# A change to a kernel

A Trainium2 kernel in raw Bass. Each change is traced through the code before it is run; then its result is given, and at the end why.

## The inputs

From the reference program:

~~~python
kernel_name = 'mk_metaformer_d1_conv_nchw256_r2_0886f8'
~~~

The reference program's inputs, by name, type and shape:

~~~text
x: float32 [16, 128, 32, 32]
L0_conv_w_qkv: float32 [768, 128]
L0_conv_w_out: float32 [128, 256]
L0_conv_b_out: float32 [128]
L0_ffn_Wr: float32 [128, 8]
L0_ffn_br: float32 [8]
L0_ffn_W1: float32 [8, 128, 128]
L0_ffn_b1: float32 [8, 128]
L0_ffn_g1: float32 [8, 128]
L0_ffn_be1: float32 [8, 128]
L0_ffn_m1: float32 [8, 128]
L0_ffn_v1: float32 [8, 128]
L0_ffn_W2: float32 [8, 128, 128]
L0_ffn_b2: float32 [8, 128]
L0_ffn_g2: float32 [8, 128]
L0_ffn_be2: float32 [8, 128]
L0_ffn_m2: float32 [8, 128]
L0_ffn_v2: float32 [8, 128]
L0_ffn_Wo: float32 [8, 128, 128]
L0_ffn_bo: float32 [8, 128]
~~~

## The kernel

This version passes the check below. Parts that the changes do not touch are left out, as marked.

~~~python
from contextlib import ExitStack
import numpy as np
import concourse.bass as bass
from concourse import mybir
F32 = mybir.dt.float32
F32R = mybir.dt.float32r
ALU = mybir.AluOpType
ACT = mybir.ActivationFunctionType
AX = mybir.AxisListType
IMAGES, C, SIDE = 16, 128, 32
PIXELS = SIDE * SIDE
CHUNKS = PIXELS // 128
HEADS, HEAD_DIM = 8, 32
LATENT = HEADS * HEAD_DIM
EXPERTS, HIDDEN = 8, 128
BANK = 512
LN_C_EPS, LN_T_EPS, BN_EPS = 1e-6, 1e-5, 1e-3
G1, V1, B1, M1, BE1, G2, V2, B2, M2, BE2 = range(10)
S1, T1, S2 = range(3)
MINUS_HALF, BN_EPS_K, ONE_C, MINUS_ONE = range(4)
CONSTANTS = {MINUS_HALF: -0.5, BN_EPS_K: BN_EPS, ONE_C: 1.0 / C, MINUS_ONE: -1.0}
TWO_MEAN, DIFFERENCE, SQUARES, BETWEEN, MINUS_MEAN, WITHIN, VARIANCE = range(7)
SHIFT, RSTD = range(2)
# ... lines 24 to 27 left out
def at(t, n):
    return isinstance(t, int) and t == n
def metaformer_kernel(nc, x, w_qkv, w_out, b_out, Wr, br, W1, W2, Wo, small, bo, ident_in, heads_in, out):
# ... lines 31 to 42 left out
    with ExitStack() as ctx:
        def sb(name, shape, dt=F32):
            return ctx.enter_context(nc.sbuf_tensor(name, shape, dt))
        def sem(name):
            return ctx.enter_context(nc.semaphore(name))
        psum = ctx.enter_context(nc.psum_tensor("psum", [128, 8, BANK], F32))
# ... lines 49 to 52 left out
        ident = sb("ident", [128, 128])
# ... lines 54 to 56 left out
        bo_sb = sb("bo_sb", [EXPERTS, C])
        bo_full = sb("bo_full", [EXPERTS, C])
# ... lines 59 to 61 left out
        route_all = sb("route_all", [128, EXPERTS, PIXELS])
        def as_tokens(n):
            return route_all[:, n].rearrange("p (n c) -> p n c", n=CHUNKS)
        heads = sb("heads", [128, 128])
        wqkv_sb = sb("wqkv_sb", [128, 6, C])
        wout_sb = sb("wout_sb", [C, LATENT])
        bout_sb = sb("bout_sb", [C, 1])
        wkT_hi = sb("wkT_hi", [C, LATENT], F32R)
        wkT_lo = sb("wkT_lo", [C, LATENT], F32R)
        w_raw = sb("w_raw", [128, 3, EXPERTS, 128])
# ... lines 72 to 74 left out
        cols = sb("cols", [HIDDEN, 3, EXPERTS])
        minus_mean = sb("minus_mean", [128, 128])
        xT = sb("xT", [128, CHUNKS, C])
        x1T = sb("x1T", [128, CHUNKS, C])
        ln_wait = sb("ln_wait", [128, CHUNKS])
# ... lines 80 to 82 left out
        x_res = [sb(f"x_res{p}", [C, PIXELS]) for p in range(2)]
        sb("spacer", [128, 56])
        xn_hi = [sb(f"xn_hi{p}", [C, PIXELS], F32R) for p in range(2)]
        xn_lo = [sb(f"xn_lo{p}", [C, PIXELS], F32R) for p in range(2)]
        ek = [route_all[:, j] for j in (0, 1)]
        ekT = route_all[:, 2:4].rearrange("p e (n d) -> p (e n) d", d=LATENT)
        negmax = sb("negmax", [128, 2])
        rawmax = sb("rawmax", [128, 2, 2])
        sums = [sb(f"sums{p}", [128, 2]) for p in range(2)]
        rsum = sb("rsum", [128, 2])
        gT = sb("gT", [C, LATENT])
# ... lines 94 to 99 left out
        rows = sb("rows", [128, 2 * PIXELS])
# ... lines 101 to 103 left out
        p_tok, p_chan, p_k, p_e, p_g = banks(0, 2), banks(2, 2), banks(4, 2), banks(6, 1), banks(7, 1)
        k_out = [p_k, p_tok]
        p_late = banks(6, 2)
        e_out = [p_e, p_tok[:, 0:BANK], p_tok[:, BANK:PIXELS], p_e]
        ident_loaded, small_loaded = sem("ident_loaded"), sem("small_loaded")
# ... lines 109 to 115 stand in the diff
        res_loaded = [sem(f"res_loaded{p}") for p in range(2)]
        x1_stored = [sem(f"x1_stored{p}") for p in range(2)]
        rows_stored, rows_loaded = [sem(f"rows_stored{p}") for p in range(2)], sem("rows_loaded")
        rows_turned, rows_moved = sem("rows_turned"), sem("rows_moved")
# ... lines 120 to 126 stand in the diff
        k_done, tx_done, y_done = sem("k_done"), sem("tx_done"), sem("y_done")
        m_done, mx_done, e_done, g_done = sem("m_done"), sem("mx_done"), sem("e_done"), sem("g_done")
        x1t_done, last_turned = sem("x1t_done"), sem("last_turned")
        exp_done, m_hi_done = sem("exp_done"), sem("m_hi_done")
        e_moved, xn_hi_done = sem("e_moved"), sem("xn_hi_done")
        copy1_done, copy2_done = sem("copy1_done"), sem("copy2_done")
# ... lines 133 to 165 left out
        routeT = sb("routeT", [EXPERTS, PIXELS])
        route_rows = heads[0:EXPERTS * CHUNKS, :]
        bias_out = x1T[:].rearrange("p n c -> p (n c)")
        sb("spacer_experts", [128, 104])
        xs_in = [sb(f"xs_in{p}", [C, PIXELS]) for p in range(2)]
        xs_hi = [sb(f"xs_hi{p}", [C, PIXELS], F32R) for p in range(2)]
        xs_lo = [sb(f"xs_lo{p}", [C, PIXELS], F32R) for p in range(2)]
        h1_hi = [sb(f"h1_hi{p}", [HIDDEN, PIXELS], F32R) for p in range(2)]
        h1_lo = [sb(f"h1_lo{p}", [HIDDEN, PIXELS], F32R) for p in range(2)]
        z2_early = [sb(f"z2_early{p}", [HIDDEN, PIXELS])[:] for p in range(2)] + [
            t[:].rearrange("p n c -> p (n c)") for t in (feat, xn2T)]
        feat_most = sb("feat_most", [C, PIXELS])
        h2w = [w_raw[:, p].rearrange("p e h -> p (e h)") for p in range(3)] + [feat_most[:]]
        h2_hi = [sb(f"h2_hi{p}", [HIDDEN, PIXELS], F32R) for p in range(2)] + xn_hi
        h2_lo = [sb(f"h2_lo{p}", [HIDDEN, PIXELS], F32R) for p in range(2)] + xn_lo
        x_in = [route_all[:, 6], route_all[:, 7], z2_early[0], z2_early[1]]
        x_tokens = [xT[:], as_tokens(4), xs_in[1][:].rearrange("p (n c) -> p n c", c=C), as_tokens(5)]
        x1_tokens = [x1T[:], w_raw[:, 2]]
# ... lines 184 to 190 stand in the diff
        route_loaded = [sem(f"route_loaded{e}") for e in range(EXPERTS)]
        x1_loaded = [sem(f"x1_loaded{p}") for p in range(2)]
        out_stored = [sem(f"out_stored{p}") for p in range(2)]
# ... lines 194 to 200 left out
        t2_ready, wo_t2_done, bo_full_done = sem("t2_ready"), sem("wo_t2_done"), sem("bo_full_done")
# ... lines 202 to 204 left out
        def slots(engine, slot, begin=BRIDGED):
# ... lines 206 to 219 left out
        def _(sp):
            sp.dma_start(ident[:], ident_in).then_inc(ident_loaded, 16)
            sp.dma_start(x_in[0][:, 0:BANK], x[0][:, 0:BANK]).then_inc(x0_loaded, 16)
            sp.dma_start(x_in[0][:, BANK:PIXELS], x[0][:, BANK:PIXELS]).then_inc(in_loaded[0], 16)
# ... lines 224 to 230 stand in the diff
            sp.dma_start(wr_sb[:], Wr).then_inc(expert_w, 16)
            sp.dma_start(br_sb[:], br).then_inc(expert_w, 16)
            for k, w in enumerate((W1, W2, Wo)):
                sp.dma_start(w_raw[:, k], w.rearrange("e c h -> c e h")).then_inc(expert_w, 16)
            for u in (2, 3):
                sp.dma_start(x_in[u], x[u]).then_inc(in_loaded[u], 16)
            def load_rows(b):
                wait(sp, xs_made, b)
                sp.dma_start(rows[:].rearrange("p (k c) -> p k c", k=2),
                             rows_dram[b + 4].rearrange("o (k c) -> o k c", k=3)[:, 0:3:2, :].to_broadcast([128, 2, PIXELS])
# ... lines 241 to 244 left out
            def step(t, r, s, n, a, c, f, d):
                p = r % 2
                q = 1 - p
                store_rows(t, p)
                if a:
# ... lines 250 to 256 stand in the diff
                if not isinstance(t, int) or t >= 2:
                    sp.wait_ge(x1_stored[p], 8 * t - 8 * p)
                if not isinstance(t, int) or t + 4 < IMAGES:
                    sp.wait_ge(xn_lo_done, t + 1)
                    wait(sp, y_moved, t)
                    sp.dma_start(x_in[r], x[t + 4]).then_inc(in_loaded[r], 16)
# ... lines 263 to 269 stand in the diff
                    sp.wait_ge(rows_stored[1], stored_count(5, 1))
                    sp.wait_ge(x1_stored[1], 16)
                    sp.wait_ge(g_done, IMAGES - 1)
                    sp.dma_start(xs_in[1][:], x1_dram[1]).then_inc(xs_loaded[1], 16)
# ... lines 274 to 291 left out
            for e in (4, 3, 5, 6, 7):
                sp.dma_start(route_all[:, e, :], route_dram[e:e + 1, :].to_broadcast([128, PIXELS])).then_inc(route_loaded[e], 16)
# ... lines 294 to 298 left out
            def load(b, p):
                sp.wait_ge(xs_lo_done, b - 1)
                sp.wait_ge(xs_hi_done, b - 1)
                sp.dma_start(xs_in[p][:], x1_dram[b]).then_inc(xs_loaded[p], 16)
# ... lines 303 to 313 left out
            for n, px in enumerate(LAST_PIECES):
# ... lines 315 to 319 left out
        def _(pe):
            def step(t, r, s, n, a, c, f, d):
                p = r % 2
                q = 1 - p
# ... lines 324 to 336 stand in the diff
                    pe.wait_ge(w1_shifted, 1)
                    pe.wait_ge(cols_done, 1)
                    spread_scales(p_chan, S2)
# ... lines 340 to 342 left out
                if f:
                    pe.wait_ge(x1_done, t - 1)
                    turn(p_chan, lambda n: x_res[p][:, 128 * n:128 * (n + 1)]).then_inc(x1t_done, 1)
# ... lines 346 to 351 left out
                if c:
                    pe.wait_ge(y_moved, t)
                    for j in range(2):
                        mm = pe.matmul(p_g[:, 256:384], wqkv_sb[:, j, :], y_sb[:, j, :], start=j == 0, stop=j == 1)
                    mm.then_inc(m_done, 1)
# ... lines 357 to 360 left out
                if c:
                    pe.wait_ge(m_lo_done, t)
                    wait(pe, copy2_done, t - 1)
# ... lines 364 to 389 stand in the diff
                        mm = pe.matmul(p_g[32 * h:32 * (h + 1), 128 * j:128 * (j + 1)],
                                       gT[:, 128 * j + 32 * h:128 * j + 32 * (h + 1)],
                                       by_head[:, j, 128 * h:128 * (h + 1)], start=True, stop=True)
                mm.then_inc(y_done, 1)
            def add_m(q):
                for n in range(2):
                    px = slice(BANK * n, BANK * (n + 1))
                    pe.matmul(p_chan[:, px], mT_hi[:], xn_hi[q][:, px], start=True, stop=False)
                    pe.matmul(p_chan[:, px], mT_hi[:], xn_lo[q][:, px], start=False, stop=False)
                    mm = pe.matmul(p_chan[:, px], mT_lo[:], xn_hi[q][:, px], start=False, stop=True)
                mm.then_inc(mx_done, 1)
            def turn_rows(t, k, bank):
                pe.wait_ge(ln_done, t + 3)
                wait(pe, rows_moved, t + 1)
                if bank is p_e and not at(t, -1):
                    pe.wait_ge(e_moved, 4 * t + 4)
                pe.transpose(bank[0:3 * CHUNKS, 384:512],
                             norms[:, k].rearrange("p f k n -> p (f k n)")[:, CHUNKS:4 * CHUNKS], ident[:]).then_inc(rows_turned, 1)
            def keep_running(count):
                for _ in range(count):
                    pe.matmul(p_late[:, 0:128], minus_mean[:], minus_mean[:], start=True, stop=True)
            def spread_scales(dst, col):
                for e in range(EXPERTS):
                    mm = pe.transpose(dst[:, 128 * e:128 * (e + 1)], cols[:, col, e:e + 1].to_broadcast([128, 128]), ident[:])
# ... lines 414 to 423 stand in the diff
                pe.wait_ge(by_head_moved, 2)
                for e in range(EXPERTS):
                    mm = pe.matmul(p_g[0:EXPERTS, 256:384], t2_diag[:].rearrange("p e f -> p (e f)")[:, 8 * e:8 * (e + 1)],
                                   w_raw[:, 2, e, :], start=e == 0, stop=e == EXPERTS - 1)
                mm.then_inc(wo_t2_done, 1)
            def turn(dst, chunk):
                return turn_part(dst, 128, chunk)
            def turn_part(dst, rows, chunk, first=0, last=CHUNKS):
                for n in range(first, last):
                    mm = pe.transpose(dst[0:rows, 128 * n:128 * (n + 1)], chunk(n), ident[:])
                return mm
            def k_half(t, p, j):
                half = slice(128 * j, 128 * (j + 1))
                if j == 0:
                    if at(t, 0):
                        pe.wait_ge(xn0_lo_done, 1)
                        pe.wait_ge(copy1_done, 1)
                        pe.wait_ge(wk_moved, 1)
# ... lines 442 to 447 stand in the diff
                        pe.wait_ge(xn_lo_done, 1)
                    for w, xs in ((wkT_hi, xn_hi), (wkT_lo, xn_hi), (wkT_hi, xn_lo)):
                        mm = pe.matmul(k_out[j][:, px], w[:, half], xs[p][:, px],
                                       start=w is wkT_hi and xs is xn_hi, stop=xs is xn_lo)
                    mm.then_inc(k_done, 1)
            def turn_e(t, i):
# ... lines 454 to 458 left out
                for n in range(2):
                    chunk = 2 * i + n
                    for j in range(2):
                        mm = pe.transpose(e_out[i][:, 256 * n + 128 * j:256 * n + 128 * (j + 1)],
                                          ek[j][:, 128 * chunk:128 * (chunk + 1)], ident[:])
                mm.then_inc(e_done, 1)
            def add_g(t, r, i):
                pe.wait_ge(e_moved, 4 * t + i + 1)
                if at(t, 0) and i == 0:
                    pe.wait_ge(bo_full_done, 1)
                for n in range(2):
                    chunk = 2 * i + n
                    mm = pe.matmul(p_g[:, 0:LATENT], x_tokens[r][:, chunk, :], ekT[:, chunk, :],
                                   start=chunk == 0, stop=chunk == CHUNKS - 1)
                if i == 3:
                    mm.then_inc(g_done, 1)
            def layer(dst, which, e, hi, lo, first, last):
                for w, part in ((w_hi, hi), (w_lo, hi), (w_hi, lo)):
                    for n in range(2):
                        px = slice(BANK * n, BANK * (n + 1))
                        mm = pe.matmul(dst[:, px], w[:, which, e, :], part[:, px],
                                       start=first and w is w_hi and part is hi, stop=last and part is lo, skip_group_check=True)
                return mm
            def half_layer1(dst, s, n):
                px = slice(BANK * n, BANK * (n + 1))
                for w, part in ((w_hi, xs_hi[0]), (w_lo, xs_hi[0]), (w_hi, xs_lo[0])):
                    mm = pe.matmul(dst[:, px], w[:, 0, s, :], part[:, px], start=w is w_hi and part is xs_hi[0],
                                   stop=part is xs_lo[0], skip_group_check=True)
                return mm
            def half_layer2(n):
                px = slice(BANK * n, BANK * (n + 1))
                for w, part in ((w_hi, h1_hi[0]), (w_lo, h1_hi[0]), (w_hi, h1_lo[0])):
                    mm = pe.matmul(z2[:, px], w[:, 1, 0, :], part[:, px], start=w is w_hi and part is h1_hi[0],
                                   stop=part is h1_lo[0], skip_group_check=True)
                return mm
# ... lines 494 to 511 left out
            def layer3(s, k, image):
# ... lines 513 to 519 left out
                if isinstance(s, int) and s == SLOTS - 1 + L3_LAG:
                    for n in range(2):
                        px = slice(BANK * n, BANK * (n + 1))
                        pe.wait_ge(last_low_done, n + 1)
                        for w, part in ((w_hi, h2_hi), (w_lo, h2_hi), (w_hi, h2_lo)):
                            mm = pe.matmul(y[:, px], w[:, 2, e, :], part[r][:, px], start=False, stop=part is h2_lo,
                                           skip_group_check=True)
                        mm.then_inc(l3_done, 1)
# ... lines 528 to 530 left out
            keep_running(6)
            pe.wait_ge(ident_loaded, 16)
            pe.wait_ge(x0_loaded, 16)
            turn_part(p_k, 128, lambda n: x_in[0][:, 128 * n:128 * (n + 1)], 0, 4).then_inc(x0_turned, 1)
# ... lines 535 to 545 stand in the diff
            mm.then_inc(wkT_done, 1)
            pe.wait_ge(ln_done, 1)
# ... lines 548 to 555 stand in the diff
            pe.wait_ge(g_moved, IMAGES)
            heads_out()
            pe.wait_ge(x1_done, IMAGES - 1)
            half_layer1(p_k, 1, 0)
            half_layer1(p_k, 1, 1).then_inc(l1_done, 1)
            pe.wait_ge(y_moved, IMAGES)
            turn_rows(IMAGES, 0, p_g)
            for j in range(2):
                mm = pe.matmul(p_g[:, 256:384], wqkv_sb[:, j, :], y_sb[:, j, :], start=j == 0, stop=j == 1)
            mm.then_inc(m_done, 1)
# ... lines 566 to 571 left out
            turn(p_late, lambda n: x_res[1][:, 128 * n:128 * (n + 1)]).then_inc(x1t_done, 1)
            layer2(1, 1)
            pe.wait_ge(copy2_done, IMAGES)
            turn_rows(IMAGES + 1, 1, p_g)
# ... lines 576 to 578 left out
            turn(p_chan, lambda n: feat[:, n, :]).then_inc(turned, 1)
            pe.wait_ge(rows_moved, IMAGES + 3)
            layer1_into(p_late, 3)
# ... lines 582 to 586 left out
            turn(p_chan, lambda n: xn2T[:, n, :]).then_inc(last_turned, 1)
# ... lines 588 to 591 left out
            for n in range(CHUNKS):
                mm = pe.matmul(p_late[:, EXPERTS * n:EXPERTS * (n + 1)], featT[:, 128 * n:128 * (n + 1)], wr_sb[:], start=True, stop=True)
            mm.then_inc(logits_done, 1)
            turn_rows(IMAGES + 2, 2, p_g)
            layer2(3, 3)
            pe.wait_ge(route_done, 1)
            pe.transpose(p_chan[0:EXPERTS * CHUNKS, 0:128], route[:].rearrange("p e n -> p (e n)"), ident[:]).then_inc(routeT_done, 1)
            pe.wait_ge(rows_moved, IMAGES + 4)
            turn(p_late, lambda n: route[:, 0, n:n + 1].to_broadcast([128, 128])).then_inc(spread, 1)
            pe.wait_ge(h1_lo_done, 5)
            turn(p_k, lambda n: route[:, 1, n:n + 1].to_broadcast([128, 128])).then_inc(spread, 1)
            pe.wait_ge(z2_moved, EARLY)
            turn(p_tok, lambda n: route[:, 2, n:n + 1].to_broadcast([128, 128])).then_inc(spread, 1)
# ... lines 605 to 607 left out
            for n in range(2):
                mm = pe.matmul(y[:, BANK * n:BANK * (n + 1)], bo_full[:], routeT[:, BANK * n:BANK * (n + 1)], start=True, stop=True)
            mm.then_inc(bias_done, 1)
            pe.wait_ge(spread_moved[0], 1)
            layer1_into(p_late, 5)
# ... lines 613 to 627 left out
        def _(act):
            def expert_weights_high(k):
                nc.scalar.copy(w_hi[:, k].rearrange("p e h -> p (e h)"),
                               w_raw[:, k].rearrange("p e h -> p (e h)")).then_inc(w_hi_done, 1)
            def step(t, r, s, n, a, c, f, d):
                p = r % 2
                q = 1 - p
                if c:
                    act.wait_ge(g_done, t)
                    wait(act, y_done, t - 1)
                    nc.scalar.copy(gT[:], p_g[:, 0:LATENT]).then_inc(g_moved, 1)
                    move_rows(t, p, p_e)
                exp_half(t, p, 0)
                if at(t, 0):
# ... lines 642 to 648 stand in the diff
                    wait(act, norm2_last, t - 3)
                    if at(t, 3):
                        act.wait_ge(w_split, 1)
                    nc.scalar.copy(x1_tokens[p], p_chan.rearrange("p (n c) -> p n c", c=C)).then_inc(copy2_done, 1)
                if c:
                    act.wait_ge(m_done, t)
                    wait(act, mx_done, t - 1)
                    nc.scalar.copy(mT_hi[:], p_g[:, 256:384]).then_inc(m_hi_done, 1)
                move_e(t, r, 0)
                move_e(t, r, 1)
                if s and not at(t, 0):
                    copy_x(t + 3, (r + 3) % 4)
# ... lines 661 to 669 left out
                if at(t, 0):
                    high_part(t, (r + 1) % 4, q)
                    copy_x(3, 3)
                    act.wait_ge(expert_w, 6 * 16)
# ... lines 674 to 682 left out
            def copy_x(u, k, src=p_k):
                act.wait_ge(tx_done, u + 1)
                nc.scalar.copy(x_tokens[k], src.rearrange("p (n c) -> p n c", c=C)).then_inc(copy1_done, 1)
            def high_part(t, k, q):
                act.wait_ge(x_scaled, t + 1)
                wait(act, mx_done, t)
                nc.scalar.copy(xn_hi[q][:], x_in[k]).then_inc(xn_hi_done, 1)
            def norm2_high(image, q):
                act.wait_ge(ln_done, image + 6)
                act.wait_ge(feat_done, image)
                k = (image + 3) % 4
                for n in range(norm2_split(image)):
# ... lines 695 to 709 stand in the diff
                    act.wait_ge(rows_stored[q], stored_count(index, q) - 16)
                nc.scalar.activation(rows_out[q][:], bank[0:3 * CHUNKS, 384:512], ACT.Identity,
                                     bias=row_bias[:, 0:1]).then_inc(rows_moved, 1)
            def first_xs_high(b):
                act.wait_ge(xs_made, b + 1)
                nc.scalar.copy(xs_hi[b][:], xs_in[b][:]).then_inc(xs_hi_done, 1)
            def move_e(t, r, i):
# ... lines 717 to 720 left out
                for n in range(2):
                    chunk = 2 * i + n
                    ins = nc.scalar.activation(ekT[:, chunk, :], e_out[i][:, LATENT * n:LATENT * (n + 1)], ACT.Identity,
                                               scale=norms[:, (r + 2) % 4, RSTD, 0, chunk:chunk + 1])
                ins.then_inc(e_moved, 1)
# ... lines 726 to 738 left out
            def z2_out(s):
                act.wait_ge(l2_done, s + 1)
                nc.scalar.copy(z2_early[s], z2).then_inc(z2_moved, 1)
            def keep_spread(e, src):
# ... lines 743 to 745 left out
                nc.scalar.copy(route_all[:, e, :], src).then_inc(spread_moved[e], 1)
            def h2_high(s, k):
                r = k % RING
                act.wait_ge(h2w_done, s + 2 if at(s, EARLY - 1) else s + 1)
                wait(act, l3_done, s - RING + 1)
                nc.scalar.copy(h2_hi[r][:], h2w[r]).then_inc(h2_hi_done, 1)
            act.wait_ge(x0_turned, 1)
# ... lines 753 to 768 stand in the diff
            nc.scalar.copy(gT[:], p_g[:, 0:LATENT]).then_inc(g_moved, 1)
            move_rows(IMAGES, 0, p_e)
            act.wait_ge(x1t_done, IMAGES - 1)
            act.wait_ge(norm2_first, IMAGES - 3 - SHARED)
            act.wait_ge(norm2_last, IMAGES - 3)
            nc.scalar.copy(x1T[:], p_tok).then_inc(copy2_done, 1)
            act.wait_ge(m_done, IMAGES)
            move_rows(IMAGES + 1, 1, p_g)
            act.wait_ge(mx_done, IMAGES - 1)
            nc.scalar.copy(mT_hi[:], p_g[:, 256:384]).then_inc(m_hi_done, 1)
# ... lines 779 to 781 left out
            nc.scalar.copy(xT[:], p_late).then_inc(copy2_done, 1)
            z2_out(1)
            move_rows(IMAGES + 2, 0, p_g)
            h1_high(2, 2)
            act.wait_ge(turned, 1)
            nc.scalar.mul(feat_most[:], p_chan, 1.0 / IMAGES).then_inc(feat_most_moved, 1)
            act.wait_ge(ln_done, IMAGES + 5)
            act.wait_ge(feat_done, IMAGES - 1)
            for n in range(norm2_split(IMAGES - 1), MIDDLE):
                ins = nc.scalar.activation(xn2T[:, n, :], xT[:, n, :], ACT.Identity,
                                           bias=norms[:, 2, SHIFT, 1, n:n + 1], scale=norms[:, 2, RSTD, 1, n:n + 1])
            ins.then_inc(norm2_middle, 1)
# ... lines 794 to 799 left out
            move_rows(IMAGES + 3, 1, p_g)
            act.wait_ge(routeT_done, 1)
            nc.scalar.copy(route_rows, p_chan[0:EXPERTS * CHUNKS, 0:128]).then_inc(routeT_moved, 1)
            z2_out(3)
            keep_spread(2, p_tok)
            h2_high(0, 0)
            keep_spread(0, p_late)
# ... lines 807 to 809 left out
            nc.scalar.copy(bias_out, y).then_inc(bias_moved, 1)
# ... lines 811 to 814 left out
            def slot(s, k, image):
# ... lines 816 to 819 left out
                if k % EXPERTS == 4 and exists(s + EXPERTS):
# ... lines 821 to 823 left out
                    nc.scalar.copy(xs_hi[p][:], xs_in[p][:]).then_inc(xs_hi_done, 1)
            slots(act, slot)
        @block.vector
        def _(dve):
            flat = [w_raw[:, k].rearrange("p e h -> p (e h)") for k in range(3)]
            def step(t, r, s, n, a, c, f, d):
# ... lines 830 to 833 left out
                if c:
# ... lines 835 to 837 left out
                    dve.wait_ge(y_done, t)
                    wait(dve, m_done, t - 1)
                    for j in range(2):
# ... lines 841 to 846 stand in the diff
                if at(t, 1):
                    scale_weights(1)
# ... lines 849 to 856 stand in the diff
                if c:
                    dve.wait_ge(m_hi_done, t)
                    nc.vector.tensor_tensor(mT_lo[:], p_g[:, 256:384], mT_hi[:].bitcast(F32), ALU.subtract).then_inc(m_lo_done, 1)
# ... lines 860 to 863 left out
                if c:
                    dve.wait_ge(mx_done, t)
                    dve.wait_ge(res_loaded[q], 8 * t + (0 if q else 8))
                    nc.vector.scalar_tensor_tensor(out=x_res[q][:], in0=p_chan, scalar=bout_sb[:, 0:1], in1=x_res[q][:],
                                                   op0=ALU.add, op1=ALU.add).then_inc(x1_done, 1)
                if a:
                    dve.wait_ge(xn_hi_done, t + 2)
                    nc.vector.tensor_tensor(xn_lo[q][:], x_in[(r + 1) % 4], xn_hi[q][:].bitcast(F32), ALU.subtract).then_inc(xn_lo_done, 1)
# ... lines 872 to 877 left out
            def scale_first(half):
                px = slice(BANK * half, BANK * (half + 1))
                dve.wait_ge(r0_spread, half + 1)
                nc.vector.tensor_tensor(x_in[0][:, px], x_in[0][:, px], p_tok[:, px], ALU.mult).then_inc(x0_scaled, 1)
            def centre(k, n, order):
                nc.vector.tensor_reduce(w_mean[:, k:k + n], wqkv_sb[:, k:k + n, :], AX.X, ALU.add).then_inc(mean_done, 1)
                dve.wait_ge(mean_done, 2 * order + 1)
                nc.vector.tensor_scalar(w_mean[:, k:k + n], w_mean[:, k:k + n], 1.0 / C, None, ALU.mult).then_inc(mean_done, 1)
                dve.wait_ge(mean_done, 2 * order + 2)
                return nc.vector.tensor_tensor(wqkv_sb[:, k:k + n, :], wqkv_sb[:, k:k + n, :],
                                               w_mean[:, k:k + n].unsqueeze(2).to_broadcast([128, n, C]), ALU.subtract)
            def scale_weights(k):
                dve.wait_ge(expert_w, 6 * 16)
                dve.wait_ge(bcast_done, k + 1)
                nc.vector.tensor_tensor(flat[k], flat[k], p_chan, ALU.mult).then_inc(scaled, 1)
            def halves(k, tokens, image):
                halves_part(k, tokens, image, 0, CHUNKS).then_inc(stats_done[k], 1)
            def halves_part(k, tokens, image, first, last):
                dve.wait_ge((copy1_done, copy2_done)[k], image + 1)
                for n in range(first, last):
                    ins = nc.vector.bn_stats(st[:, k, n, :], tokens[:, n, :])
                return ins
            def norm2_part(image, tokens):
# ... lines 901 to 903 left out
                for n in range(norm2_split(image)):
                    ins = nc.vector.tensor_scalar(xn2T[:, n, :], tokens[:, n, :], norms[:, k, RSTD, 1, n:n + 1],
                                                  norms[:, k, SHIFT, 1, n:n + 1], ALU.mult, ALU.add)
                ins.then_inc(norm2_first, 1)
            def statistics(t, ks):
# ... lines 909 to 916 left out
                nc.vector.tensor_tensor(o[:, SQUARES], h[:, :, :, 2], h[:, :, :, 5], ALU.add).then_inc(sums_done, 1)
# ... lines 918 to 921 left out
                nc.vector.scalar_tensor_tensor(out=o[:, WITHIN], in0=o[:, SQUARES], scalar=1.0 / C, in1=eps[:, ks],
                                               op0=ALU.mult, op1=ALU.add).then_inc(terms_done, 1)
                dve.wait_ge(terms_done, t + 3)
                nc.vector.tensor_tensor(o[:, VARIANCE], o[:, WITHIN], o[:, BETWEEN], ALU.add).then_inc(var_done, 1)
            def head_max(t, j):
                for n in range(2):
                    dve.wait_ge(k_done, 4 * t + 2 * j + n + 1)
                    nc.vector.tensor_reduce(rawmax[:, j, n:n + 1], k_out[j][:, BANK * n:BANK * (n + 1)], AX.X, ALU.max).then_inc(max_done, 1)
# ... lines 930 to 938 left out
            def weigh(s, k):
# ... lines 940 to 948 left out
                if at(s, 0) or at(s, 1):
                    dve.wait_ge(spread, s + 1)
                    weights = (p_late, p_k)[s]
# ... lines 952 to 957 left out
            def finish(b, p):
                dve.wait_ge(l3_done, EXPERTS * (b + 1))
                dve.wait_ge(x1_biased, b + 1)
                nc.vector.tensor_tensor(x_res[p][:], y, x_res[p][:], ALU.add).then_inc(out_done, 1)
# ... lines 962 to 964 left out
                nc.vector.bn_stats(st[:, 0, n, :], x_tokens[0][:, n, :])
            dve.wait_ge(copy1_done, 1)
            for n in range(4, CHUNKS):
# ... lines 968 to 978 stand in the diff
            nc.vector.tensor_tensor(xn_lo[0][:, 0:BANK], x_in[0][:, 0:BANK], xn_hi[0][:, 0:BANK].bitcast(F32),
                                    ALU.subtract).then_inc(xn0_lo_done, 1)
            dve.wait_ge(xn_hi_done, 1)
            nc.vector.tensor_tensor(xn_lo[0][:, BANK:PIXELS], x_in[0][:, BANK:PIXELS], xn_hi[0][:, BANK:PIXELS].bitcast(F32),
# ... lines 983 to 991 left out
            for j in range(2):
                ins = nc.vector.tensor_scalar(y_sb[:, j, :], p_g[:, 128 * j:128 * (j + 1)], rsum[:, j:j + 1], None, ALU.mult)
            ins.then_inc(y_moved, 1)
            halves_part(1, x1T, IMAGES - 2, 0, CHUNKS).then_inc(stats_done[1], 1)
            dve.wait_ge(m_hi_done, IMAGES)
            nc.vector.tensor_tensor(mT_lo[:], p_g[:, 256:384], mT_hi[:].bitcast(F32), ALU.subtract).then_inc(m_lo_done, 1)
# ... lines 998 to 1000 left out
            nc.vector.scalar_tensor_tensor(out=x_res[1][:], in0=p_chan, scalar=bout_sb[:, 0:1], in1=x_res[1][:],
                                           op0=ALU.add, op1=ALU.add).then_inc(x1_done, 1)
# ... lines 1003 to 1011 left out
            nc.vector.scalar_tensor_tensor(out=featT, in0=p_chan, scalar=1.0 / IMAGES, in1=feat_most[:],
                                           op0=ALU.mult, op1=ALU.add).then_inc(feat_moved, 1)
            dve.wait_ge(logits_done, 1)
            nc.vector.tensor_tensor(logits[:], p_late[:, 0:CHUNKS * EXPERTS].rearrange("p (n e) -> p n e", e=EXPERTS),
                                    br_sb[:].unsqueeze(1).to_broadcast([128, CHUNKS, EXPERTS]), ALU.add).then_inc(step_done, 1)
# ... lines 1017 to 1019 left out
            nc.vector.tensor_tensor(shifted[:], logits[:], top[:].unsqueeze(2).to_broadcast([128, CHUNKS, EXPERTS]),
                                    ALU.subtract).then_inc(step_done, 1)
            dve.wait_ge(grown_done, 1)
            nc.vector.tensor_reduce(total[:], grown[:], AX.X, ALU.add).then_inc(step_done, 1)
# ... lines 1024 to 1026 left out
            nc.vector.tensor_tensor(route[:].rearrange("p e n -> p n e"), grown[:], share[:].unsqueeze(2).to_broadcast([128, CHUNKS, EXPERTS]),
# ... lines 1028 to 1045 left out
            for n in range(2):
                px = slice(BANK * n, BANK * (n + 1))
# ... lines 1048 to 1050 left out
            for n, px in enumerate(LAST_PIECES):
                dve.wait_ge(l3_done, SLOTS + (n > 0))
                nc.vector.tensor_tensor(x_res[1][:, px], y[:, px], x_res[1][:, px], ALU.add).then_inc(last_done, 1)
        @block.gpsimd
        def _(pool):
            nc.gpsimd.memset(minus_mean[:], -1.0 / 128).then_inc(const_set, 1)
# ... lines 1057 to 1067 left out
            def bn(ins):
                steps[0] += 1
                ins.then_inc(bn_step, 1)
                pool.wait_ge(bn_step, steps[0])
            pool.wait_ge(small_loaded, 16)
            def scales(k, g, v, s):
                bn(nc.gpsimd.tensor_tensor(bn_std[:, k], small_sb[:, v], const[:, BN_EPS_K, 0:EXPERTS], ALU.add))
                bn(nc.gpsimd.tensor_tensor(bn_tmp[:, k], bn_std[:, k], const[:, MINUS_HALF, 0:EXPERTS], ALU.pow))
# ... lines 1076 to 1081 stand in the diff
                nc.gpsimd.tensor_tensor(cols[:, T1], bn_std[:, 0], const[:, ONE_C, 0:EXPERTS], ALU.mult).then_inc(first_cols_done, 1)
            def second_layer():
                scales(1, G2, V2, S2)
                bn(nc.gpsimd.tensor_tensor(bn_std[:, 1], small_sb[:, B2], small_sb[:, M2], ALU.subtract))
                bn(nc.gpsimd.tensor_tensor(bn_tmp[:, 1], bn_std[:, 1], cols[:, S2], ALU.mult))
                nc.gpsimd.tensor_tensor(t2[:], bn_tmp[:, 1], small_sb[:, BE2], ALU.add).then_inc(cols_done, 1)
# ... lines 1088 to 1091 left out
            def statistics(t, k, ks):
# ... lines 1093 to 1095 left out
                ins = nc.gpsimd.tensor_tensor(norms[:, k, RSTD, ks], terms[:, VARIANCE, ks],
                                              const[:, MINUS_HALF].rearrange("p (k n) -> p k n", k=2)[:, ks], ALU.pow)
                if ks.stop == 1:
                    ins.then_inc(ln_done, 1)
                else:
                    ins.then_inc(rstd_done, 1)
# ... lines 1102 to 1104 left out
            def norm2(image, k, src, chunks):
                pool.wait_ge(ln_done, image + 6)
                wait(pool, feat_done, image)
                nc.gpsimd.tensor_tensor(ln_wait[:], const[:, ONE_C, 0:CHUNKS], const[:, ONE_C, 0:CHUNKS], ALU.add)
                for n in chunks:
                    ins = nc.gpsimd.tensor_scalar(xn2T[:, n, :], src[:, n, :], norms[:, k, RSTD, 1, n:n + 1],
                                                  norms[:, k, SHIFT, 1, n:n + 1], ALU.mult, ALU.add)
                ins.then_inc(norm2_last, 1)
            def scale_x(t, k):
                pool.wait_ge(r_loaded, 16 * t + 16)
                pool.wait_ge(tx_done, t + 2)
                nc.gpsimd.tensor_tensor(x_in[k], x_in[k], rstd_rows(t), ALU.mult).then_inc(x_scaled, 1)
            def scale_xs(b, p):
                pool.wait_ge(xs_loaded[p], 8 * b + (8 if p else 16))
                pool.wait_ge(rows_loaded, 16 * b + 16)
                nc.gpsimd.tensor_tensor(xs_in[p][:], xs_in[p][:], rows[:, PIXELS:], ALU.mult).then_inc(xs_scaled, 1)
            def shift_xs(b, p):
                pool.wait_ge(xs_scaled, b + 1)
                nc.gpsimd.tensor_tensor(xs_in[p][:], xs_in[p][:], rows[:, 0:PIXELS], ALU.add).then_inc(xs_made, 1)
            def low_part(k, count):
                pool.wait_ge(w_hi_done, count)
                nc.gpsimd.tensor_tensor(w_lo[:, k].rearrange("p e h -> p (e h)"), w_raw[:, k].rearrange("p e h -> p (e h)"),
                                        w_hi[:, k].rearrange("p e h -> p (e h)").bitcast(F32), ALU.subtract).then_inc(w_split, 1)
            def split_low(b, p):
                pool.wait_ge(xs_hi_done, b + 1)
                nc.gpsimd.tensor_tensor(xs_lo[p][:], xs_in[p][:], xs_hi[p][:].bitcast(F32), ALU.subtract).then_inc(xs_lo_done, 1)
# ... lines 1131 to 1160 left out
            def add_feature(image):
# ... lines 1162 to 1165 left out
                nc.gpsimd.tensor_tensor(feat[:], feat[:], xn2T[:], ALU.add).then_inc(feat_done, 1)
# ... lines 1167 to 1170 left out
            def bias_x1(b, p):
                pool.wait_ge(x1_loaded[p], 8 * b + (8 if p else 16))
                nc.gpsimd.tensor_tensor(x_res[p][:], x_res[p][:], bias_out, ALU.add).then_inc(x1_biased, 1)
# ... lines 1174 to 1232 left out
~~~

## The check

Each version is built for the chip and then run in the instruction-level simulator with its race detector on. The run must end, and the outputs must be finite and agree with the reference within bounds. A version can fail by a data race, a semaphore race, a deadlock, NaN or inf, wrong values, a read of memory that it has not written, or a refusal by the build. The simulator fills memory that was never written with NaN and refuses most reads of bytes that still belong to an earlier tile. The race detector takes semaphore waits and drains, with what follows from them, as order. Queue order serves between TensorE's matmuls and transposes, except in the row-tile case below; on another engine it does not order a compute instruction's write after an earlier compute instruction's read, whatever the distance. It also counts as data races, when nothing orders them, two engines on one PSUM bank and 32-partition quadrant, reads included; two matmuls from different row tiles of one tiling mode into one bank and quadrant; and two Pool instructions in which different Q7 cores both read or both write the same 16 partitions, the cores being counted from each operand's start partition. A wait on an engine's compute instruction covers its earlier compute instructions. Most reads of SBUF or PSUM bytes last written under another tensor's name are refused, padding included.

## Change 1, to the kernel above

~~~diff
--- before.py
+++ after.py
@@ -109,7 +109,7 @@
         x0_loaded, x0_turned, x0_copied = sem("x0_loaded"), sem("x0_turned"), sem("x0_copied")
         x0_scaled, xn0_hi_done, xn0_lo_done = sem("x0_scaled"), sem("xn0_hi_done"), sem("xn0_lo_done")
         r0_spread, r_loaded, x_scaled = sem("r0_spread"), sem("r_loaded"), sem("x_scaled")
-        first_cols_done = sem("first_cols_done")
+        first_cols_done, scale1_done = sem("first_cols_done"), sem("scale1_done")
         attn_w = sem("attn_w")
         expert_w = sem("expert_w")
         in_loaded = [sem(f"in_loaded{r}") for r in range(4)]
@@ -120,7 +120,7 @@
         xs_scaled, xs_made = sem("xs_scaled"), sem("xs_made")
         const_set = sem("const_set")
         wT_done, wkT_done, wk_hi_done, wk_moved = sem("wT_done"), sem("wkT_done"), sem("wk_hi_done"), sem("wk_moved")
-        mean_done, wk_centred, w_centred, wout_spread = sem("mean_done"), sem("wk_centred"), sem("w_centred"), sem("wout_spread")
+        mean_done, wk_centred, w_centred, wout_turned = sem("mean_done"), sem("wk_centred"), sem("w_centred"), sem("wout_turned")
         by_head_done, by_head_moved = sem("by_head_done"), sem("by_head_moved")
         bn_step, cols_done, bcast_done, scaled = sem("bn_step"), sem("cols_done"), sem("bcast_done"), sem("scaled")
         shift_done, w1_shifted, w_hi_done, w_split = sem("shift_done"), sem("w1_shifted"), sem("w_hi_done"), sem("w_split")
@@ -184,7 +184,7 @@
         def rstd_rows(t):
             return xs_in[0][:] if isinstance(t, int) and t < 4 else w_raw[:, 0].rearrange("p e h -> p (e h)")
         by_head = feat_most[:].rearrange("p (j n) -> p j n", j=2)
-        wout_by_head = xs_in[0][:].rearrange("p (j h c) -> p j h c", j=2, h=4)
+        woutT = xs_in[0][:, 0:LATENT]
         z1, z2, y = [banks(4, 2), banks(6, 2)], banks(0, 2), banks(2, 2)
         xs_loaded = [sem(f"xs_loaded{p}") for p in range(2)]
         route_stored = sem("route_stored")
@@ -224,7 +224,6 @@
             sp.dma_start(small_sb[:], small).then_inc(small_loaded, 16)
             sp.dma_start(wqkv_sb[:], w_qkv.rearrange("(t p) c -> p t c", p=128)).then_inc(attn_w, 16)
             sp.dma_start(wout_sb[:], w_out).then_inc(attn_w, 16)
-            sp.dma_start(heads[:], heads_in).then_inc(attn_w, 16)
             sp.dma_start(bout_sb[:], b_out).then_inc(attn_w, 16)
             sp.dma_start(x_in[1], x[1]).then_inc(in_loaded[1], 16)
             sp.dma_start(bo_sb[:], bo).then_inc(expert_w, 16)
@@ -250,7 +249,7 @@
                     sp.wait_ge(rows_stored[p], stored_count(t, p))
                     wait(sp, x_scaled, t)
                     if at(t, 0):
-                        sp.wait_ge(by_head_done, 2)
+                        sp.wait_ge(by_head_done, 1)
                     if not isinstance(t, int):
                         sp.wait_ge(w_split, 2)
                     sp.dma_start(rstd_rows(t), rows_dram[t, 0:1, PIXELS:2 * PIXELS].to_broadcast([128, PIXELS])).then_inc(r_loaded, 16)
@@ -263,7 +262,7 @@
                 if at(t, IMAGES - 4):
                     sp.wait_ge(rows_stored[0], stored_count(4, 0))
                     sp.wait_ge(x1_stored[0], 16)
-                    sp.wait_ge(by_head_done, 2)
+                    sp.wait_ge(by_head_done, 1)
                     load_rows(0)
                     sp.dma_start(xs_in[0][:], x1_dram[0]).then_inc(xs_loaded[0], 16)
                 if at(t, IMAGES - 1):
@@ -324,13 +323,8 @@
                 k_half(t, p, 0)
                 k_half(t, p, 1)
                 if at(t, 0):
-                    pe.wait_ge(copy1_done, 2)
-                    product_by_head(0)
-                    product_by_head(1)
-                    pe.wait_ge(wk_moved, 1)
-                    pe.wait_ge(first_cols_done, 1)
-                    spread_scales(p_chan, S1)
-                    pe.wait_ge(by_head_moved, 1)
+                    pe.wait_ge(expert_w, 6 * 16)
+                    shifts_through_wo()
                     turn_rows(-1, 3, p_e)
                     turn_x(2, 2, 1)
                 if at(t, 1):
@@ -364,26 +358,27 @@
                     add_m(q)
                 turn_e(t, 2)
                 if at(t, 0):
-                    pe.wait_ge(expert_w, 6 * 16)
-                    shifts_through_wo()
+                    shift_weights()
                 add_g(t, r, 0)
                 turn_e(t, 3)
+                add_g(t, r, 1)
+                add_g(t, r, 2)
                 if at(t, 0):
-                    shift_weights()
                     turn_x(3, 3, 1)
-                for i in range(1, 4):
-                    add_g(t, r, i)
+                add_g(t, r, 3)
                 turn_rows(t, r, p_e)
             def turn_x(u, k, exponentials):
                 pe.wait_ge(in_loaded[k], in_count(u, k))
                 pe.wait_ge(exp_done, exponentials)
                 pe.wait_ge(copy1_done, u)
                 turn(p_k, lambda n: x_in[k][:, 128 * n:128 * (n + 1)]).then_inc(tx_done, 1)
-            def product_by_head(j):
-                pe.wait_ge(w_centred, 1)
-                pe.wait_ge(wout_spread, j + 1)
-                pe.matmul((p_e, p_g)[j], wqkv_sb[:, 4 + j, :], wout_by_head[:, j].rearrange("p h c -> p (h c)"),
-                          start=True, stop=True).then_inc(by_head_done, 1)
+            def products_by_head():
+                for j in range(2):
+                    for h, bank in enumerate((p_tok[:, 0:BANK], p_tok[:, BANK:PIXELS], p_e, p_g)):
+                        rows_of_head = slice(HEAD_DIM * h, HEAD_DIM * (h + 1))
+                        mm = pe.matmul(bank[:, 128 * j:128 * (j + 1)], wqkv_sb[rows_of_head, 4 + j, :],
+                                       woutT[rows_of_head, 128 * j:128 * (j + 1)], start=True, stop=True)
+                mm.then_inc(by_head_done, 1)
             def heads_out():
                 for j in range(2):
                     for h in range(4):
@@ -414,10 +409,11 @@
                 mm.then_inc(bcast_done, 1)
             def shift_weights():
                 pe.wait_ge(scaled, 1)
+                pe.wait_ge(first_cols_done, 1)
                 for e in range(EXPERTS):
-                    pe.matmul(p_chan[:, 128 * e:128 * (e + 1)], minus_mean[:], w_raw[:, 0, e, :], start=True, stop=False)
-                    mm = pe.matmul(p_chan[:, 128 * e:128 * (e + 1)], cols[:, T1, e:e + 1].to_broadcast([128, 128]), ident[:],
-                                   start=False, stop=True)
+                    pe.transpose(p_chan[:, 128 * e:128 * (e + 1)], cols[:, T1, e:e + 1].to_broadcast([128, 128]), ident[:])
+                    mm = pe.matmul(p_chan[:, 128 * e:128 * (e + 1)], minus_mean[:], w_raw[:, 0, e, :], start=False, stop=True,
+                                   skip_group_check=True)
                 mm.then_inc(shift_done, 1)
             def shifts_through_wo():
                 pe.wait_ge(t2_ready, 1)
@@ -442,6 +438,8 @@
                     else:
                         pe.wait_ge(xn_lo_done, t + 1)
                         pe.wait_ge(copy1_done, min(t + 3, IMAGES) if isinstance(t, int) else t + 3)
+                if at(t, 0) and j == 1:
+                    pe.wait_ge(by_head_moved, 1)
                 for n in range(2):
                     px = slice(BANK * n, BANK * (n + 1))
                     if at(t, 0) and (j, n) == (0, 1):
@@ -535,11 +533,13 @@
             pe.wait_ge(in_loaded[0], 16)
             turn_part(p_k, 128, lambda n: x_in[0][:, 128 * n:128 * (n + 1)], 4, CHUNKS).then_inc(tx_done, 1)
             keep_running(5)
-            pe.wait_ge(attn_w, 4 * 16)
+            pe.wait_ge(attn_w, 3 * 16)
             for j in range(2):
                 mm = pe.transpose(p_chan[:, BANK + 128 * j:BANK + 128 * (j + 1)],
                                   wout_sb[:, 128 * j:128 * (j + 1)], ident[:])
             mm.then_inc(wT_done, 1)
+            pe.wait_ge(in_loaded[1], 16)
+            turn(p_late, lambda n: x_in[1][:, 128 * n:128 * (n + 1)]).then_inc(tx_done, 1)
             pe.wait_ge(wk_centred, 1)
             for k in range(2):
                 mm = pe.transpose(p_chan[:, 128 * k:128 * (k + 1)], wqkv_sb[:, 2 + k, :], ident[:])
@@ -548,8 +548,14 @@
             for first in (0, 4):
                 turn_part(p_tok, 128, lambda n: norms[:, 2, RSTD, 0, n:n + 1].to_broadcast([128, 128]),
                           first, first + 4).then_inc(r0_spread, 1)
-            pe.wait_ge(in_loaded[1], 16)
-            turn(p_late, lambda n: x_in[1][:, 128 * n:128 * (n + 1)]).then_inc(tx_done, 1)
+            pe.wait_ge(wk_moved, 1)
+            pe.wait_ge(wout_turned, 1)
+            pe.wait_ge(scale1_done, 1)
+            spread_scales(p_chan, S1)
+            pe.wait_ge(copy1_done, 2)
+            pe.wait_ge(w_centred, 1)
+            pe.wait_ge(x0_scaled, 2)
+            products_by_head()
             rounds(pe, step)
             pe.wait_ge(h1_lo_done, 1)
             turn(p_tok, lambda n: x_res[0][:, 128 * n:128 * (n + 1)]).then_inc(x1t_done, 1)
@@ -642,7 +648,6 @@
                     move_rows(0, 0, p_e)
                 exp_half(t, p, 1)
                 if at(t, 0):
-                    move_by_head(1)
                     copy_x(2, 2)
                 if f:
                     act.wait_ge(x1t_done, t - 1)
@@ -695,15 +700,11 @@
                     ins = nc.scalar.activation(xn2T[:, n, :], x1_tokens[q][:, n, :], ACT.Identity,
                                                bias=norms[:, k, SHIFT, 1, n:n + 1], scale=norms[:, k, RSTD, 1, n:n + 1])
                 ins.then_inc(norm2_first, 1)
-            def move_by_head(j):
-                act.wait_ge(by_head_done, j + 1)
-                nc.scalar.copy(by_head[:, j], (p_e, p_g)[j]).then_inc(by_head_moved, 1)
-            def spread_wout(j):
-                act.wait_ge(wT_done, 1)
-                for h in range(4):
-                    ins = nc.scalar.activation(wout_by_head[:, j, h], p_chan[:, BANK + 128 * j:BANK + 128 * (j + 1)], ACT.Identity,
-                                               scale=heads[:, HEAD_DIM * h:HEAD_DIM * h + 1])
-                ins.then_inc(wout_spread, 1)
+            def move_by_head(k):
+                act.wait_ge(by_head_done, 1)
+                nc.scalar.copy(by_head.rearrange("p j (h o) -> p h j o", h=4)[:, 2 * k:2 * (k + 1)],
+                               (p_tok, p_late)[k].rearrange("p (h x) -> p h x", h=2)[:, :, 0:LATENT]
+                               .rearrange("p h (j o) -> p h j o", j=2)).then_inc(by_head_moved, 1)
             def move_rows(index, q, bank):
                 act.wait_ge(rows_turned, index + 1)
                 if not isinstance(index, int) or index >= 2:
@@ -753,16 +754,17 @@
             nc.scalar.copy(x_tokens[0][:, 0:4, :], p_k[:, 0:BANK].rearrange("p (n c) -> p n c", c=C)).then_inc(x0_copied, 1)
             act.wait_ge(tx_done, 1)
             nc.scalar.copy(x_tokens[0][:, 4:CHUNKS, :], p_k[:, BANK:PIXELS].rearrange("p (n c) -> p n c", c=C)).then_inc(copy1_done, 1)
-            spread_wout(0)
+            act.wait_ge(wT_done, 1)
+            nc.scalar.copy(woutT, p_chan[:, BANK:BANK + LATENT]).then_inc(wout_turned, 1)
             act.wait_ge(wkT_done, 1)
             nc.scalar.copy(wkT_hi[:], p_chan[:, 0:LATENT]).then_inc(wk_hi_done, 1)
+            copy_x(1, 1, p_late)
             act.wait_ge(x0_scaled, 1)
             nc.scalar.copy(xn_hi[0][:, 0:BANK], x_in[0][:, 0:BANK]).then_inc(xn0_hi_done, 1)
             act.wait_ge(x0_scaled, 2)
             nc.scalar.copy(xn_hi[0][:, BANK:PIXELS], x_in[0][:, BANK:PIXELS]).then_inc(xn_hi_done, 1)
-            copy_x(1, 1, p_late)
-            spread_wout(1)
             move_by_head(0)
+            move_by_head(1)
             rounds(act, step)
             act.wait_ge(g_done, IMAGES)
             act.wait_ge(y_done, IMAGES - 1)
@@ -841,6 +843,8 @@
                         ins = nc.vector.tensor_scalar(y_sb[:, j, :], p_g[:, 128 * j:128 * (j + 1)], rsum[:, j:j + 1], None, ALU.mult)
                     ins.then_inc(y_moved, 1)
                 if at(t, 0):
+                    dve.wait_ge(wo_t2_done, 1)
+                    nc.vector.tensor_tensor(bo_full[:], p_g[0:EXPERTS, 256:384], bo_sb[:], ALU.add).then_inc(bo_full_done, 1)
                     centre(0, 2, 2)
                     scale_weights(0)
                     halves(0, x_tokens[2], 2)
@@ -849,8 +853,6 @@
                 if n:
                     statistics(t, slice(0, 2 if d else 1))
                 if at(t, 0):
-                    dve.wait_ge(wo_t2_done, 1)
-                    nc.vector.tensor_tensor(bo_full[:], p_g[0:EXPERTS, 256:384], bo_sb[:], ALU.add).then_inc(bo_full_done, 1)
                     dve.wait_ge(shift_done, 1)
                     dve.wait_ge(scaled, 1)
                     nc.vector.tensor_tensor(flat[0], flat[0], p_chan, ALU.add).then_inc(w1_shifted, 1)
@@ -968,11 +970,11 @@
                 ins = nc.vector.bn_stats(st[:, 0, n, :], x_tokens[0][:, n, :])
             ins.then_inc(stats_done[0], 1)
             statistics(-2, OF_X)
-            dve.wait_ge(attn_w, 4 * 16)
+            dve.wait_ge(attn_w, 3 * 16)
             centre(2, 2, 0).then_inc(wk_centred, 1)
+            centre(4, 2, 1).then_inc(w_centred, 1)
             dve.wait_ge(wk_hi_done, 1)
             nc.vector.tensor_tensor(wkT_lo[:], p_chan[:, 0:LATENT], wkT_hi[:].bitcast(F32), ALU.subtract).then_inc(wk_moved, 1)
-            centre(4, 2, 1).then_inc(w_centred, 1)
             scale_first(0)
             scale_first(1)
             dve.wait_ge(xn0_hi_done, 1)
@@ -1076,6 +1078,7 @@
                 bn(nc.gpsimd.tensor_tensor(cols[:, s], bn_tmp[:, k], small_sb[:, g], ALU.mult))
             def first_layer():
                 scales(0, G1, V1, S1)
+                nc.gpsimd.tensor_copy(ln_wait[:], cols[:, S1]).then_inc(scale1_done, 1)
                 bn(nc.gpsimd.tensor_tensor(bn_std[:, 0], small_sb[:, B1], small_sb[:, M1], ALU.subtract))
                 bn(nc.gpsimd.tensor_tensor(bn_tmp[:, 0], bn_std[:, 0], cols[:, S1], ALU.mult))
                 bn(nc.gpsimd.tensor_tensor(bn_std[:, 0], bn_tmp[:, 0], small_sb[:, BE1], ALU.add))
~~~

### Trace

1. The diff, hunk by hunk.
 - New semaphore `scale1_done`; `wout_spread` becomes `wout_turned`.
 - `woutT` is `xs_in[0][:, 0:256]`.
 - SP drops the `heads` load; two waits go from `by_head_done` 2 to 1.
 - PE step 0: the products and the S1 spread leave; `shifts_through_wo` comes early, `shift_weights` before `add_g(0)`, `add_g(1)` and `add_g(2)` before `turn_x(3, 3, 1)`.
 - `products_by_head`: eight K=32 matmuls into banks 0, 1, 6 and 7.
 - `shift_weights`: a transpose, then an accumulating matmul in `p_chan`.
 - `k_half` waits `by_head_moved`.
 - PE prologue: image 1 is turned earlier; spread and products come before `rounds`.
 - ACT: `move_by_head` reads `p_tok` and `p_late`; `copy_x(1, 1, p_late)` is earlier.
 - DVE: `bo_full` and `centre(4, 2, 1)` are earlier; `attn_w` is awaited at 48.
 - Pool: a copy into `ln_wait` raises `scale1_done`.

2. Counts. The remaining `attn_w` loads are `wqkv_sb`, `wout_sb` and `bout_sb`, so 48 is the full sum, and both printed waits ask for `3 * 16`. `by_head_done` rises once and its waits ask 1. `by_head_moved` rises twice, from `move_by_head(0)` and `(1)`; `shifts_through_wo` asks 2. `tx_done` still goes 1 (image 0), 2 (image 1), 3 by `turn_x(2, 2, 1)`. `bcast_done` still becomes 1 through the first spread. The counts agree.

3. Does anything still read `heads` unloaded? The printed users are the removed `spread_wout` and `route_rows = heads[0:EXPERTS * CHUNKS, :]`, which ACT writes with `nc.scalar.copy(route_rows, ...)`. No printed read is left without a writer.

4. Who writes `woutT`? PE transposes `wout_sb` into `p_chan[:, 512:768]`, raising `wT_done`; ACT copies it, raising `wout_turned`; PE waits for that before the products. The bytes belong to `xs_in[0]` under one name. The later DMA into `rstd_rows(0)` waits `by_head_done` 1, on the last product, which covers the earlier ones. Closed.

5. Are the products legal and collision-free? Head h takes partitions 32h to 32h+31 of both operands: starts 0, 32, 64, 96, which the Trainium skill's TensorE page lists as row positions. Head 0 writes only bank 0, head 1 bank 1, head 2 bank 6, head 3 bank 7, at columns 0:128 for j=0 and 128:256 for j=1. No bank gets two row tiles, so the cross-row-tile collision cannot arise. Each is `start=True` and complete in itself.

6. Earlier users of those banks. `p_tok` held the `r0_spread` transposes, read by `scale_first`; PE waits `x0_scaled` 2. `p_late` held image 1, read by `copy_x(1, 1, p_late)`; PE waits `copy1_done` 2. Both are released before the first product.

7. Later users. `k_half` with j=1 writes `p_tok` after `by_head_moved` 1. `turn_rows(-1, 3, p_e)` writes bank 6: did its wait vanish with the removed `by_head_moved` line? `shifts_through_wo()` stands just before it on PE and contains `pe.wait_ge(by_head_moved, 2)`, which covers ACT's reads of banks 6 and 7. Closed there.

8. Values of `move_by_head`. The source is `[p, h, j, o]` with strides 512, 128, 1; the destination is `by_head` with o at 128h and j at 512, heads 2k and 2k+1. For k=1, h=1 it reads bank 7, head 3, and lands at columns 384:512. `heads_out` reads `by_head[:, j, 128 * h:...]`, which matches. Row 32h+d of `woutT` and of `wqkv_sb[:, 4 + j, :]` both name latent 128j+32h+d, so the sum covers one head.

9. `shift_weights`: e=0 transposes T1 into columns 0:128, giving row i, column k the value T1[k], the same as the old product with `ident`. The second matmul has `start=False`. Does it add or overwrite? The skill's PSUM page says a matmul without `first_mm` adds where the bit is set, and that an fp32 transpose did set its bits; the no-bit exception is for bf16 and fp8 outputs. At e=1 the transpose may clear bank 2's bits, but block 0 is complete by then; e=4 starts bank 3, and e=7 ends likewise. Addition holds. `scaled` 1 and `first_cols_done` 1 precede it, so DVE's read of `p_chan` and Pool's T1 are ordered.

10. S1 spread: `wk_moved` frees bank 2, `wout_turned` bank 3. `scales` waits on its last `bn`, then `tensor_copy(ln_wait, cols[:, S1])` raises `scale1_done`. Shapes are `[128, 8]` on both sides, SBUF only. T1 written later is in other columns than S1. Closed.

11. `bo_full` on DVE waits `wo_t2_done`, issued by PE after `k_half(0, ..., 1)`; `add_g(0)` still waits `bo_full_done` before writing `p_g`. DVE cannot meet bank 7 with PE.

12. Is a cycle made? Prologue: ACT needs `tx_done` 2 (loads only), then `x0_scaled`; DVE needs `wk_hi_done`, then `r0_spread`; PE issues `r0_spread` before waiting on `copy1_done` 2 and `x0_scaled` 2. It advances. In step 0, DVE's wait on `wo_t2_done` needs `t2_ready`, `expert_w` and `by_head_moved` 2. All six `expert_w` loads are issued before SP's rounds.

13. `t2_ready` is raised in lines left out. If Pool raised it after `scale_x(0, ...)`, which waits `r_loaded` 16, there would be a cycle, because PE's `turn_rows(-1, 3, p_e)` now follows `shifts_through_wo`. The printed lines do not place it.

14. `add_g(0, r, 2)` waits `e_moved` 3 before `turn_x(3, 3, 1)`, and ACT's `copy_x(3, 3)` needs that turn. `move_e(0, r, 2)` stands in lines left out, either 661 to 669 (before it) or after. `add_g(3)` staying behind the turn fits `move_e(2)` being before. Undecided by printed lines, with no shown fault.

15. Weighing. The riskiest new access is PE's write of bank 6 in `turn_rows(-1, 3, p_e)`, closed by `pe.wait_ge(by_head_moved, 2)`. Values and bank reuse close on printed lines. The remaining danger is a cycle through steps 13 and 14, which only unseen lines could create. The forecast is a pass, with deadlock as the next most likely result.

Verdict before the run: it passes the check (chance of passing: 70 in 100).

### Result

The version passed the check. It also gave the right result on a Trainium2 chip.

## Why change 1 passed

A near version failed with a data race:

~~~text
PsumBankConflict: PSUM bank conflict (core 0): PE WRITE(psum) and the earlier PE WRITE(psum) both use PSUM bank 6, partitions 0-31, and nothing orders them: the earlier instruction is PE instruction #48 and engine PE is only synchronized with PE instructions through #31. PSUM collision: two Tensor Engine matmuls from different row tiles (stationary operands at SBUF partitions 0 and 32, tiling mode 32x128) write the same PSUM bank quadrant (partitions 0-127 and 0-127) without ordering. The PE array runs different row tiles of one tiling mode concurrently; on trn2 this is NRT error 1004 (PSUM_COLLISION) at 4 or more fp32 columns per matmul and silently wrong sums at 1-2 columns.
[cut]
~~~

From that version to this one (the hunks that bear on the fault; 2 others are left out):

~~~diff
--- before.py
+++ after.py
@@ -373,9 +373,10 @@
                 pe.wait_ge(copy1_done, u)
                 turn(p_k, lambda n: x_in[k][:, 128 * n:128 * (n + 1)]).then_inc(tx_done, 1)
-            def product_by_head(j):
-                for h in range(4):
-                    rows_of_head = slice(HEAD_DIM * h, HEAD_DIM * (h + 1))
-                    mm = pe.matmul((p_e, p_g)[j][:, 128 * h:128 * (h + 1)], wqkv_sb[rows_of_head, 4 + j, :],
-                                   woutT[rows_of_head, 128 * j:128 * (j + 1)], start=True, stop=True)
+            def products_by_head():
+                for j in range(2):
+                    for h, bank in enumerate((p_tok[:, 0:BANK], p_tok[:, BANK:PIXELS], p_e, p_g)):
+                        rows_of_head = slice(HEAD_DIM * h, HEAD_DIM * (h + 1))
+                        mm = pe.matmul(bank[:, 128 * j:128 * (j + 1)], wqkv_sb[rows_of_head, 4 + j, :],
+                                       woutT[rows_of_head, 128 * j:128 * (j + 1)], start=True, stop=True)
                 mm.then_inc(by_head_done, 1)
             def heads_out():
@@ -438,4 +439,6 @@
                         pe.wait_ge(xn_lo_done, t + 1)
                         pe.wait_ge(copy1_done, min(t + 3, IMAGES) if isinstance(t, int) else t + 3)
+                if at(t, 0) and j == 1:
+                    pe.wait_ge(by_head_moved, 1)
                 for n in range(2):
                     px = slice(BANK * n, BANK * (n + 1))
@@ -552,6 +555,6 @@
             pe.wait_ge(copy1_done, 2)
             pe.wait_ge(w_centred, 1)
-            product_by_head(0)
-            product_by_head(1)
+            pe.wait_ge(x0_scaled, 2)
+            products_by_head()
             rounds(pe, step)
             pe.wait_ge(h1_lo_done, 1)
@@ -698,7 +701,9 @@
                                                bias=norms[:, k, SHIFT, 1, n:n + 1], scale=norms[:, k, RSTD, 1, n:n + 1])
                 ins.then_inc(norm2_first, 1)
-            def move_by_head(j):
-                act.wait_ge(by_head_done, j + 1)
-                nc.scalar.copy(by_head[:, j], (p_e, p_g)[j]).then_inc(by_head_moved, 1)
+            def move_by_head(k):
+                act.wait_ge(by_head_done, 1)
+                nc.scalar.copy(by_head.rearrange("p j (h o) -> p h j o", h=4)[:, 2 * k:2 * (k + 1)],
+                               (p_tok, p_late)[k].rearrange("p (h x) -> p h x", h=2)[:, :, 0:LATENT]
+                               .rearrange("p h (j o) -> p h j o", j=2)).then_inc(by_head_moved, 1)
             def move_rows(index, q, bank):
                 act.wait_ge(rows_turned, index + 1)
~~~

The riskiest place is the eight K=32 products. Their stationary operands start at partitions 0, 32, 64 and 96, so they sit in four row tiles. The message and the Trainium skill's PSUM page give the rule: TensorE writes from different row tiles of one tiling mode into one bank and quadrant collide, and queue order does not separate them.

The line that keeps this right is `for h, bank in enumerate((p_tok[:, 0:BANK], p_tok[:, BANK:PIXELS], p_e, p_g))`: head h writes only bank 0, 1, 6 or 7, and j picks the columns, so both matmuls in a bank come from one row tile.

The near version wrote `(p_e, p_g)[j][:, 128 * h:128 * (h + 1)]`: all four heads of j=0 went to bank 6. Its message names bank 6 and stationary operands at partitions 0 and 32, tiling mode 32x128; likely heads 0 and 1 of j=0.

Spreading over `p_tok` needs further order, which this version adds. `pe.wait_ge(x0_scaled, 2)` lets DVE finish reading `p_tok` before the products, and `pe.wait_ge(by_head_moved, 1)` in `k_half` lets ACT finish `move_by_head(0)` before `p_tok` is overwritten. For banks 6 and 7, `pe.wait_ge(copy1_done, 2)` stands before and `shifts_through_wo` waits `by_head_moved` 2 after.

The trace in hindsight. Step 5 decided it: it assigns head h to one bank and names the row-tile collision that the near version met. Steps 6 and 7 close the reuse of `p_tok` and `p_late`. Step 7 rests on a wait inside `shifts_through_wo` whose line, `pe.wait_ge(by_head_moved, 2)`, is printed. Steps 13 and 14 rested on left-out lines (where `t2_ready` is raised, where `move_e(0, r, 2)` stands) and said so; the simulator's pass settles both doubts about a cycle there. The chip's right result agrees with step 9's addition onto the transposed T1.

To carry over. When a matmul is split into K=32 slices at partitions 0, 32, 64 and 96, check that each row tile writes its own PSUM bank or quadrant, or that a wait or an explicit drain orders the writes, then check the waits that free each newly used bank before the write and after its evacuation.
